# A change to a kernel

A Trainium2 kernel in raw Bass. Each change is traced through the code before it is run; then its result is given, and at the end why.

## The kernel

This version passes the check below. Parts that the changes do not touch are left out, as marked.

~~~python
from contextlib import ExitStack
import concourse.bass as bass
from concourse import mybir
P = 128
F32 = mybir.dt.float32
BF16 = mybir.dt.bfloat16
I32 = mybir.dt.int32
ALU = mybir.AluOpType
ACT = mybir.ActivationFunctionType
AX = mybir.AxisListType.X
DVE = mybir.EngineType.DVE
PE = mybir.EngineType.PE
# ... lines 13 to 26 left out
def gnn(nc, x, src, dst, edge_attr, edge_type, conv_w, attn_l, attn_r, h_bias, gcn_w, gcn_b, cluster,
        eps, ee_w1, ee_b1, ee_w2, ee_b2, w1, b1, g1, be1, w2, b2, g2, be2, w3, b3, bn_g, bn_b,
        gamma, beta, w_l, b_l, w_r, out):
    N, D = x.shape
    E = src.shape[0]
    R, H, _, DH = conv_w.shape
    RH = R * H
    K = gcn_w.shape[1]
# ... lines 35 to 37 left out
    NT = -(-N // P)
    NJ = NT // 2
    NTAIL = N - (NT - 1) * P
    NPAD = NT * P
    LB, LT = 4, 125
    T = LB * LT
    IT = T // 10
    IL = IT // 2
# ... lines 46 to 50 left out
    NB = 20
    NS = T // NB
    HB_ = H * NB
    assert NS * NB == T and R * RW * 2 + 4096 <= 8256
    PAD_DST = 8000.0
# ... lines 56 to 62 stand in the diff
            return ctx.enter_context(nc.sbuf_tensor(name, shape, dt))
        def sem(name):
            return ctx.enter_context(nc.semaphore(name))
        PS = ctx.enter_context(nc.psum_tensor("PS", [P, 8, 512], F32))
        X = sb("X", [P, NT, D])
        SUMS = sb("SUMS", [P, 5, AW])
        SL = sb("SL", [P, 10, D])
        OHB = sb("OHB", [P, 1280])
        AL = sb("AL", [P, 2048])
        BG = sb("BG", [P, 15872])
        DREL = sb("DREL", [P, T + 5])
# ... lines 74 to 79 stand in the diff
        EPSC = sb("EPSC", [P, 1])
        W1A = sb("W1A", [ED + 1, D])
# ... lines 82 to 91 left out
        DG = sb("DG", [P, NT])
        COL = sb("COL", [P, 16])
# ... lines 94 to 96 left out
        QC = sb("QC", [LT, 4, LB])
        QI = sb("QI", [LT, 2, LB], I32)
        ONES = sb("ONES", [P, P])
        ACC, HS = SUMS[:, 0:3, :], SUMS[:, 3:5, :]
        AG = SUMS[:, 1:3, :]
        DEG = SUMS[:, 0, :]
        B2C, B1C, CSUM, CB2, SC2 = COL[:, 0:2], COL[:, 2:4], COL[:, 4:6], COL[:, 6:8], COL[:, 8:9]
        ACF = ACC.rearrange("p a n -> p (a n)")
        HSF = HS.rearrange("p a n -> p (a n)")
        SLF = SL[:, :, :].rearrange("p a n -> p (a n)")
        WALL = ACF[:, 0:4096].rearrange("p (c n) -> p c n", c=2)
        ATT = ACF[:, 4096:8192].rearrange("p (i n) -> p i n", i=2)
# ... lines 109 to 111 left out
        RELQ = HSF[0:LT, 6304:6560].bitcast(BF16)
# ... lines 113 to 115 left out
        DF, SF = (SLF[0:LT, 1536 + 512 * i:2048 + 512 * i] for i in range(2))
# ... lines 117 to 125 left out
        FS, MX, GX = (HSF[0:HB_, 128 + P * i:256 + P * i] for i in range(3))
        ARG, EXS = HSF[0:HB_, 512:513 + P], HSF[0:HB_, 704:705 + P]
# ... lines 128 to 133 stand in the diff
        RB = SA[:, 6144:6784].bitcast(BF16).rearrange("p (h e) -> p h e", h=2)
        QR = SA[0:1, 6784:6784 + T].bitcast(I32)
# ... lines 136 to 140 left out
        HTR = BG[:, 15360:15872].rearrange("p (i c n) -> p i c n", i=2, c=2)
        CSR = AL[:, D:2 * D].rearrange("p (c n) -> p c n", c=2)
# ... lines 143 to 145 left out
        Y = AL[:, 960:960 + NT * K].rearrange("p (t k) -> p t k", k=K)
        HM = [BG[:, 15104:15616], AL[:, 1260:1772], BG[:, 15616:15872]]
        Z = AL[:, 1260:1260 + NT * K].rearrange("p (t k) -> p t k", k=K)
        ZM = AL[:, 1560:1560 + NT]
# ... lines 150 to 153 left out
        SLOTS = [SL, BG[:, 10240:12800].rearrange("p (k n) -> p k n", k=10)]
# ... lines 155 to 158 left out
        HIN = OHB[:, 0:512].rearrange("p (i c n) -> p i c n", i=2, c=2)
        H2R = OHB[:, 512:1024].rearrange("p (i n) -> p i n", i=2)
# ... lines 161 to 167 stand in the diff
            if name not in S:
# ... lines 169 to 177 stand in the diff
        PS_CARRY = PS[0:HB_, 5, 0:2]
        PS_EX = PS[:, 6, 0:HB_]
        PS_RESC = PS[:, 6, 128:131]
# ... lines 181 to 187 stand in the diff
            ins.then_inc(s(name), 1)
            eng.wait_ge(s(name), value)
        def pairs(eng, step=None, per=0):
# ... lines 191 to 207 left out
        def bc(ap, shape):
            return ap.broadcast_to(shape)
        def rows(d, t):
            return d[bass.ds(t * P, P), :]
        block = ctx.enter_context(nc.Block())
        @block.sync
        def _(sp):
            def load(dst_ap, src_ap, name):
                sp.dma_start(dst_ap, src_ap).then_inc(s(name), 16)
            def row(ap, n):
                return ap.partition_broadcast(n)
# ... lines 219 to 233 left out
            sp.wait_ge(s("x_tail_zero"), 1)
            load(X[0:NTAIL, NT - 1, :], x[(NT - 1) * P:N, :], "x_in")
# ... lines 236 to 243 stand in the diff
                load(EW2[:, :, :], ee_w2.rearrange("(c p) n -> p c n", p=P), "small_in")
# ... lines 245 to 250 left out
                for c in range(2):
# ... lines 252 to 258 stand in the diff
            sp.wait_ge(s("rel_out"), 16)
            with sp.Fori(0, IT) as u:
# ... lines 261 to 267 stand in the diff
            for t, a in ((BR[0], b1), (B3R, b3), (GNR, bn_g), (BNR, bn_b)):
                load(t, row(a, P), "mlp_in")
            ea_even = edge_attr[0:EFULL * P, :].rearrange("(v q p) f -> p v q f", q=2, p=P)
            def edge_rows(par, u, last):
                sp.wait_ge(s("ea_used"), IT * par + u + 1)
# ... lines 273 to 279 left out
            sp.wait_ge(s("f0_done"), NT)
# ... lines 281 to 291 left out
            sp.wait_ge(s("agg_ps"), 3 * T + 20)
            load(BR[1], row(b2, P), "mlp_late")
            load(W3S, w3.rearrange("(c p) n -> p c n", p=P), "mlp_late")
            for j in pairs(sp):
                for i in range(2):
                    sp.wait_ge(s(f"h2r_free{i}"), j + 1)
                    load(H2R[:, i, :], rows(h2_d, 2 * j + i), f"h2r_in{i}")
            for i in range(2):
                sp.wait_ge(s(f"m_y{i}"), NJ)
            for w, a in ((0, w_l), (1, w_r)):
# ... lines 302 to 311 stand in the diff
                load(out[5 * q * P:(5 * q + n) * P, :].rearrange("(t p) d -> p t d", p=P), X[:, 5 * q:5 * q + n, :], "out")
            load(out[(NT - 1) * P:N, :], X[0:NTAIL, NT - 1, :], "out")
            sp.wait_ge(s("out"), 16 * (NT // 5 + 1))
            for i in range(2):
                sp.wait_ge(s(f"stage_out{i}"), 16 * NJ)
            sp.wait_ge(s("y_out"), 16)
        @block.gpsimd
        def _(pool):
            step = Steps(pool, s("pool_steps"))
            step(pool.memset(IDENT[:, :], 0.0))
            pool.affine_select(out=IDENT[:, :], in_=IDENT[:, :], compare_op=ALU.not_equal, fill=1.0, base=0,
                               pattern=[[-1, P]], channel_multiplier=1).then_inc(s("const_ready"), 1)
            pool.iota(IOTA[:, :], pattern=[[1, P]], base=0, channel_multiplier=0,
                      allow_small_or_imprecise_dtypes=True).then_inc(s("const_ready"), 1)
            pool.iota(IOTP[:, :], pattern=[[P, 2]], base=0, channel_multiplier=1,
                      allow_small_or_imprecise_dtypes=True).then_inc(s("const_ready"), 1)
            def gather(g, table, width):
                for t in range(T):
                    if t % 5 == 0:
                        pool.wait_ge(s("agg_ps"), T * (g - 1) + t + 5)
                    pool.indirect_dma_start(
                        SLOTS[t // 10 % 2][:, t % 10, 0:width], None, table,
                        bass.IndirectOffsetOnAxis(ap=IDXS[:, t:t + 1], axis=0),
                    ).then_inc(gath[t // 5 % 4], 16)
            def gather_feat(table):
                for t in range(T):
                    if t % 5 == 0 and t >= 3 * NB:
                        pool.wait_ge(s("agg_ps"), t - 3 * NB + 5 + 20)
# ... lines 340 to 342 left out
                    ).then_inc(rows_in[t // NB % 3], 16)
            pool.wait_ge(s("n0_tp"), NT)
            step(pool.memset(SEL, 0.0))
            step(pool.affine_select(out=SEL[:, 0, :], in_=SEL[:, 0, :], compare_op=ALU.not_equal, fill=1.0, base=NB,
                                    pattern=[[-NB, P]], channel_multiplier=1))
            for c in range(2):
                v = SEL[:, 1 + c, :].rearrange("p (h n) -> p h n", h=2)
# ... lines 350 to 357 stand in the diff
            pool.wait_ge(s("y_out"), 16)
            gather(2, y_d, K)
            pool.wait_ge(s("h2_out0"), 16)
            pool.wait_ge(s("h2_out1"), 16)
# ... lines 362 to 373 stand in the diff
            def rstd(l):
# ... lines 375 to 411 left out
            def soft_take(b):
                act.wait_ge(s("ex_ps"), b + 1)
                act.activation(EXT[:, b % 2, :, 1:H + 1].rearrange("p k h -> p h k"),
                               PS_EX.rearrange("p (h k) -> p h k", h=H), ACT.Copy).then_inc(s("ex_sb"), 1)
# ... lines 416 to 429 left out
            for c in range(8):
# ... lines 431 to 437 stand in the diff
                with act.Fori(0, IT) as u:
                    n = IT * par + u
                    act.wait_ge(s("ea_used"), n + 2)
                    act.activation(EAT[0:ED, 0:4, :], PS[0:ED, 2, :].rearrange("p (k n) -> p k n", k=4), ACT.Copy)
                    act.activation(EAT[0:ED, 4, :], PS[0:ED, 6, D:D + P], ACT.Copy).then_inc(s("ea_t"), 1)
                    for q in range(3):
# ... lines 444 to 452 stand in the diff
                act.activation(STRS[q // 5][:, (q % 5) * 4 * P:((q % 5) * 4 + n) * P], PS[0:K, q % 4, 0:n * P],
                               ACT.Copy).then_inc(s("g1_st"), 1)
# ... lines 455 to 487 left out
            for i in range(2):
                act.wait_ge(s(f"m_y{i}"), NJ)
# ... lines 490 to 492 left out
            rstd(4)
# ... lines 494 to 512 stand in the diff
            for bank, q in ((4, 0), (5, 2)):
                for b in range(LB):
# ... lines 515 to 520 left out
            def turn_ring(l, t):
                pe.wait_ge(s(f"n{l}_hr"), t + 1)
                if t >= 4:
# ... lines 524 to 530 stand in the diff
                if t >= 2:
# ... lines 532 to 537 left out
                        last.then_inc(s("elr_ps"), 1)
# ... lines 539 to 545 stand in the diff
                    last = pe.matmul(PS[:, 4 + q, :], HT[:, c, t * P:(t + 1) * P], WALL[:, c, q * 512:(q + 1) * 512],
                                     start=(c == 0), stop=(c == 1))
                last.then_inc(s("tab_ps"), 1)
            def er_half(u, h, qs):
                pe.wait_ge(s("oht_ready"), 2 * u + h + 3)
                pe.wait_ge(s("er_done"), 2 * u + h + 1)
                for k in range(5):
                    o = PS[:, h, k * 3 * RH:(k + 1) * 3 * RH]
                    q = qs[5 * h + k]
                    pe.matmul(o, OHT[:, h, 0, k * P:(k + 1) * P], ERB[:, bass.ds(q, 3 * RH)], start=True, stop=False)
# ... lines 556 to 562 stand in the diff
                if halves * 4 * NT <= n * 2 * IT:
                    u, h = halves // 2, halves % 2
                    if h == 0:
                        _, qs = nc.values_load_multi_w_load_instructions(
                            QR[:, 10 * u:10 * u + 10], engines=[PE], min_val=0, max_val=(NT - 1) * 3 * RH,
                            skip_runtime_bounds_check_because="clamped to the last node tile when it was computed")
# ... lines 569 to 574 stand in the diff
            def soft_ends(b):
# ... lines 576 to 594 left out
            def gat_sum(b, k):
                n = NB * b + k
                bank = AGG_BANKS[n % 4]
# ... lines 598 to 602 left out
                pe.wait_ge(s("added"), n + 7)
                pe.matmul(PS[0:H + 1, bank, 0:P], EXT[:, b % 2, k, :], OH[:, k % 10, :], start=True, stop=True)
# ... lines 605 to 615 stand in the diff
                    if b + 1 < NS and k in SOFT_PE:
                        SOFT_PE[k](b + 1)
                    gat_sum(b, k)
            def edge_sums(g, par=None, beside=None):
# ... lines 620 to 627 left out
                def agg(w, b, k):
                    u = 2 * w + b
                    n = T * (g - 1) + 10 * u + k
                    bank = sum_bank(g, 10 * b + k)
# ... lines 632 to 685 left out
                step_pair(IL - 1, True)
# ... lines 687 to 693 stand in the diff
                n = min(512, AW - 512 * c)
# ... lines 695 to 703 left out
            for t in range(NT + 2):
                if t < NT:
                    turn_ring(1, t)
                if t >= 2:
                    v = t - 2
                    pe.wait_ge(s("n1_ht"), v + 1)
# ... lines 710 to 731 stand in the diff
                        pe.wait_ge(s("g1_st"), q - 3)
# ... lines 733 to 806 left out
            for w in range(2):
# ... lines 808 to 831 stand in the diff
                    pe.wait_ge(s("o_ready"), t - 7)
# ... lines 833 to 837 left out
        def _(dve):
            step = Steps(dve, s("dve_steps"))
            tt, ts, stt, cp = dve.tensor_tensor, dve.tensor_scalar, dve.scalar_tensor_tensor, dve.tensor_copy
            for t, v in ((DI, int(PAD_DST)), (SI, 0), (TI, 0)):
                dve.memset(t, v).then_inc(s("edge_pads"), 1)
            dve.memset(D80[:, NS - 1, :], int(PAD_DST)).then_inc(s("edge_pads"), 1)
            dve.memset(X[:, NT - 1, :], 0.0).then_inc(s("x_tail_zero"), 1)
# ... lines 845 to 847 left out
            v3 = lambda a: a.rearrange("t (b e) -> t b e", b=LB)
# ... lines 849 to 854 left out
            step(ts(QI[:, 1, :], QI[:, 0, :], 7, 7, ALU.logical_shift_right, ALU.logical_shift_left))
# ... lines 856 to 863 stand in the diff
            cp(IDXS[:, :], PS[:, 1, 0:T]).then_inc(s("idx_ready"), 1)
# ... lines 865 to 892 left out
            def norm_scale(l):
                dve.engine_nop().then_inc(s("norm_stats"), 1)
# ... lines 895 to 897 left out
                    .then_inc(s("norm_scale"), 1)
# ... lines 899 to 906 stand in the diff
                    step(dve.tensor_reduce(AW_[:, c, a * RH:(a + 1) * RH],
# ... lines 908 to 914 stand in the diff
# ... lines 915 to 918 left out
            for q in range(4):
# ... lines 920 to 922 left out
                cp(ELS[:, 8 * q:8 * q + n, :], v[:, :, 0, :]).then_inc(s("elr_done"), 1)
# ... lines 924 to 930 stand in the diff
            step(dve.memset(er3[:, NT:NT + 1, :, :], 0.0))
            for a in range(3):
                step(cp(er3[:, 0:NT, a, :], er1))
# ... lines 934 to 940 stand in the diff
# ... lines 941 to 960 left out
            with dve.Fori(0, IT - 1) as u:
                step.enter(u, 2)
# ... lines 963 to 982 stand in the diff
                step(tt(ET.rearrange("p (h k) -> p k h", h=H), RING[:, b % 3, :, D:RW],
                        AL[:, H * NB * b:H * NB * (b + 1)].rearrange("p (k h) -> p k h", h=H), ALU.add))
                stt(out=ET, in0=ET, scalar=0.2, in1=ET, op0=ALU.mult, op1=ALU.max).then_inc(s("e_in"), 1)
# ... lines 986 to 1020 left out
            dve.sem_inc(s("added"), 10)
            SOFT_DVE = {0: soft_in, 3: soft_local, 6: soft_rows, 9: soft_shift}
            for b in range(NS):
                _, base = nc.values_load_multi_w_load_instructions(
                    BASE[:, NB * b:NB * (b + 1)], engines=[DVE], min_val=0, max_val=N,
                    skip_runtime_bounds_check_because="clamped to N when it was computed")
                for k in range(NB):
# ... lines 1028 to 1030 left out
                    if b > 0 and k == 0:
                        dve.wait_ge(s("ex_ps"), b + 1)
                        dve.wait_ge(s("added"), n + 10)
# ... lines 1034 to 1037 left out
                    dve.wait_ge(s("agg_ps"), n + 21)
# ... lines 1039 to 1045 stand in the diff
            dve.wait_ge(s("added"), T + 10)
            def edge_adds(g, par=None, beside=None):
                def one_hot(u, h):
                    k = slice(5 * (h % 2), 5 * (h % 2) + 5)
                    mine(dve, tt(OH[:, k, :], bc(IOTA[:, :].unsqueeze(1), [P, 5, P]),
                                 bc(DREL[:, bass.ds(10 * u + 5 * h, 5)].unsqueeze(2), [P, 5, P]), ALU.is_equal),
                         "oh_ready", oh_count(g, u, h))
                def add(base, bank, part, first, planes, o):
                    a = SUMS[0:part, first:first + planes, bass.ds(base, P)]
                    v = PS[0:part, bank, o:o + planes * P].rearrange("p (a n) -> p a n", a=planes)
                    return tt(a, a, v, ALU.add)
                def step_pair(w, beside=()):
                    for b in range(2):
                        u = 2 * w + b
                        one_hot(u, 1)
                        _, base = nc.values_load_multi_w_load_instructions(
                            BASE[:, bass.ds(10 * u, 10)], engines=[DVE], min_val=0, max_val=N,
                            skip_runtime_bounds_check_because="clamped to N when it was computed")
                        for k in range(10):
                            n = T * (g - 1) + 10 * u + k
                            bank = sum_bank(g, 10 * b + k)
                            hid = par is not None and k % 2 == par
                            dve.wait_ge(s("agg_ps"), n + 21)
                            dve.wait_ge(s("added"), n + 10)
                            if g == 2:
                                last = add(base[k], bank, K, 1, 1, 0)
                                if hid:
                                    last = add(base[k], bank, P, 3, 2, D)
                            else:
                                last = add(base[k], bank, P, 1, 4 if hid else 2, 0)
                            last.then_inc(s("added"), 1)
                            if (b, k) in beside:
                                beside[b, k](w)
                            if k == 6:
                                one_hot(u, 2)
                one_hot(0, 0)
                if beside:
                    with dve.Fori(0, NJ) as w:
                        step_pair(w, beside)
# ... lines 1085 to 1093 stand in the diff
                if t < NT:
# ... lines 1095 to 1108 left out
            for t in range(NT):
# ... lines 1110 to 1138 stand in the diff
                    tt(X[:, t, :], X[:, t, :], PS[:, 4 + t % 4, 0:D], ALU.add).then_inc(s("g1_done"), 1)
# ... lines 1140 to 1217 left out
            with dve.Fori(0, NJ - 1) as j:
                step.enter(j, 4 * 3 + 2 * 7 + 2)
                dense_pair(j, True)
                step.leave(NJ - 1)
# ... lines 1222 to 1253 stand in the diff
                    tt(v[:, 1:3], v[:, 1:3], bc(v[:, 0:1], [P, 2, 5 * P]), ALU.mult).then_inc(s("o_mean"), 1)
                if q >= 1:
                    for t in range(5 * q - 5, 5 * q):
                        dve.wait_ge(s("o_ps"), t + 1)
                        tt(X[:, t, :], X[:, t, :], PS[:, t % 8, 0:D], ALU.add).then_inc(s("o_ready"), 1)
# ... lines 1259 to 1282 left out
~~~

## The check

Each version is built for the chip and then run in the instruction-level simulator with its race detector on. The run must end, and the outputs must be finite and agree with the reference within bounds. A version can fail by a data race, a semaphore race, a deadlock, NaN or inf, wrong values, a read of memory that it has not written, or a refusal by the build. The simulator fills memory that was never written with NaN and refuses most reads of bytes that still belong to an earlier tile.

## Change 1, to the kernel above

~~~diff
--- before.py
+++ after.py
@@ -56,7 +56,9 @@
     feat_d = nc.dram_tensor("feat_d", (NPAD, R * RW), F32).ap()
     y_d = nc.dram_tensor("y_d", (NPAD, K), F32).ap()
     h2_d = nc.dram_tensor("h2_d", (NPAD, D), F32).ap()
-    h3_d = nc.dram_tensor("h3_d", (NPAD, D), F32).ap()
+    AD = 512 + NPAD
+    TR = T - 1
+    a_d = nc.dram_tensor("a_d", (NPAD, AD), BF16).ap()
     rel_d = nc.dram_tensor("rel_d", (T * P,), BF16).ap()
     with ExitStack() as ctx:
         def sb(name, shape, dt=F32):
@@ -74,6 +76,7 @@
         IDXST = sb("IDXST", [P, T], I32)
         IDXS = sb("IDXS", [P, T], I32)
         BASE = sb("BASE", [1, T], I32)
+        VAL = sb("VAL", [P, T], BF16)
         IDENT = sb("IDENT", [P, P])
         IOTA = sb("IOTA", [P, P])
         IOTP = sb("IOTP", [P, 2])
@@ -128,6 +131,12 @@
         SFR, SBR, KF4, KB4 = (HSF[0:1, 896 + 128 * i:896 + 128 * i + H * (NB + 1)] for i in range(4))
         CFB = HSF[0:1, 1408:1408 + 2 * HB_].rearrange("o (i n) -> o i n", i=2)
         RDN = HSF[:, 1600:1600 + NT * H].rearrange("p (t h) -> p t h", h=H)
+        KEY, MULT = HSF[:, 1760:1760 + T], HSF[:, 2260:2260 + T]
+        ZRO = HSF[:, 2816:2816 + AD // 4].bitcast(BF16)
+        TCOL = HSF[:, 4000:4000 + T]
+        IDXA = HSF[:, 4500:4500 + T].bitcast(I32)
+        SAME = HSF[:, 5000:5128].bitcast(BF16).rearrange("p (i n) -> p i n", i=2)
+        BROW = OHB[0:1, 320:320 + T]
         RING = BG[:, 0:3 * NB * RW].rearrange("p (i k n) -> p i k n", i=3, k=NB)
         HT = BG[:, 0:2 * NPAD].rearrange("p (c n) -> p c n", c=2)
         SA = BG[:, 2 * NPAD:15872]
@@ -161,7 +170,13 @@
         WRAW = HSF[:, 0:1024].rearrange("p (w o n) -> p w o n", w=2, o=2)
         WLR = HSF[:, 1024:2048].rearrange("p (w c n) -> p w c n", w=2, c=2)
         HALL = BG[:, 0:NT * D].rearrange("p (t n) -> p t n", n=D)
-        HR3 = AL[:, 0:2 * D].rearrange("p (i n) -> p i n", i=2)
+        HIMID = BG[:, 7680:15360].bitcast(BF16).rearrange("p (t a n) -> p t a n", t=NT, a=2)
+        LO = HSF[:, 2816:2816 + NT * D // 2].bitcast(BF16).rearrange("p (t n) -> p t n", t=NT)
+        REST = OHB[:, :].rearrange("p (t n) -> p t n", t=5)
+        VB = OHB[:, 0:1024].rearrange("p (c n) -> p c n", c=2)
+        AR = [(SLF[:, 512 * k:512 * k + 512] if k < 5 else AL[:, 512 * k - 2560:512 * k - 2048]).bitcast(BF16)
+              for k in range(7)]
+        GROUPS = [(1024 * g, min(1024, AD - 1024 * g)) for g in range(-(-AD // 1024))]
         GMR, BTR, BLR = (HSF[:, 2048 + D * i:2048 + D * (i + 1)] for i in range(3))
         S = {}
         def s(name):
@@ -169,9 +184,16 @@
                 S[name] = sem(name)
             return S[name]
         AGG_BANKS = [0, 1, 3, 7]
-        SAGE_BANKS = [0, 1, 6, 7]
         gath = [sem(f"gathered{k}") for k in range(4)]
         rows_in = [sem(f"rows_in{k}") for k in range(3)]
+        PE_MARKS = {n: i + 1 for i, n in enumerate((
+            "cw_ps", "base_ps", "f0_den", "n1_ps", "cb2_ps", "f1_tp", "w3_ps"))}
+        DVE_MARKS = {n: i + 1 for i, n in enumerate((
+            "relq_ready", "prep_ready", "aw_ready", "er_parts", "er_all", "base_row",
+            "gat_start", "adj_ready", "dg_in", "y_ready", "edge_start", "z_shift",
+            "z_soft"))}
+        landed = [s(n) for n in ("rb_in0", "rb_in1", "stage_out0", "stage_out1", "h2r_in0", "h2r_in1", "ea_in")]
+        before = [16 * IT] * 2 + [16 * NJ] * 4 + [2 * 16 * 2 * IT]
         PS_E = PS[0:HB_, 2, 0:P]
         PS_IOTA = PS[:, 2, P:2 * P]
         PS_FIRST, PS_LAST = (PS[0:1, 4, i * H * (NB + 1):(i + 1) * H * (NB + 1)] for i in range(2))
@@ -181,7 +203,7 @@
         def gathered(eng, g, w, b, h):
             eng.wait_ge(gath[2 * b + h], 5 * 16 * (IL * (g - 2) + w + 1))
         def sum_bank(g, t):
-            return (SAGE_BANKS if g == 4 else AGG_BANKS)[t % 4]
+            return AGG_BANKS[t % 4]
         def oh_count(g, u, h):
             return (2 * IT + 1) * (g - 1) + 2 * u + h + 1
         def mine(eng, ins, name, value):
@@ -236,8 +258,8 @@
             for c in range(2):
                 load(WALL[:, c, :].rearrange("p (r d) -> p r d", r=RH),
                      conv_w.rearrange("r h i d -> i (r h) d")[c * P:(c + 1) * P], "conv_in")
-            load(ATT[:, 0, :], row(attn_l.rearrange("r h d -> (r h d)"), P), "attn_in")
-            load(ATT[:, 1, :], row(attn_r.rearrange("r h d -> (r h d)"), P), "attn_in")
+            load(ATT[:, 0, :], row(attn_l.rearrange("r h d -> (r h d)"), P), "conv_in")
+            load(ATT[:, 1, :], row(attn_r.rearrange("r h d -> (r h d)"), P), "conv_in")
             with nc.allow_non_contiguous_dma(reason="small weight columns"):
                 load(W1A[0:ED, :], ee_w1, "small_in")
                 load(W1A[ED:ED + 1, :], ee_b1.rearrange("(o n) -> o n", o=1), "small_in")
@@ -252,7 +274,7 @@
                     load(ZR[:, 0, c * K:(c + 1) * K], cluster.rearrange("k (c p) -> c p k", p=P)[c], "small_in")
                 for i, a in enumerate((g1, be1, g2, be2)):
                     load(COL8[:, i, :], a.rearrange("(c p) -> p c", p=P), "small_in")
-            sp.wait_ge(s("relq_ready"), 1)
+            sp.wait_ge(s("dve_mark"), DVE_MARKS["relq_ready"])
             load(rel_d.rearrange("(b t e) -> t b e", b=LB, e=P), RELQ.rearrange("t (b e) -> t b e", b=LB), "rel_out")
             sp.wait_ge(s("n0_tp"), NT)
             load(HB, row(h_bias, P), "hb_in")
@@ -261,7 +283,11 @@
                 for h in range(2):
                     sp.wait_ge(s("oht_ready"), 2 * u + h + 1)
                     load(RB[:, h, :], rel_d[bass.ds((10 * u + 5 * h) * P, 5 * P)].partition_broadcast(P), f"rb_in{h}")
-            sp.wait_ge(s("y_ready"), 1)
+            sp.wait_ge(s("zero_ready"), 1)
+            for t in range(NT):
+                sp.wait_ge(s("agg_ps"), 20 + 15 * t)
+                load(rows(a_d, t).rearrange("p (a n) -> p a n", a=2), bc(ZRO.unsqueeze(1), [P, 2, AD // 2]), "a_zero")
+            sp.wait_ge(s("dve_mark"), DVE_MARKS["y_ready"])
             load(y_d.rearrange("(t p) k -> p t k", p=P), Y, "y_out")
             load(W1S, w1.rearrange("(c p) n -> p c n", p=P), "mlp_in")
             load(W2S, w2.rearrange("(c p) n -> p c n", p=P), "mlp_in")
@@ -302,10 +328,15 @@
                 load(WRAW[:, w, :, :], a.rearrange("(o p) n -> p o n", p=P), "l3_in")
             for t, a in ((GMR, gamma), (BTR, beta), (BLR, b_l)):
                 load(t, row(a, P), "l3_in")
-            for q in range(NT // 5):
-                sp.wait_ge(s("h3_rows"), q + 1)
-                load(h3_d[5 * q * P:5 * (q + 1) * P, :].rearrange("(t p) d -> p t d", p=P), HALL[:, 5 * q:5 * q + 5, :],
-                     "h3_out")
+            for i in range(2):
+                sp.wait_ge(s(f"h2r_free{i}"), NJ + 1)
+            sp.wait_ge(s("a_set"), 16 * TR)
+            for g, (c0, w) in enumerate(GROUPS):
+                for t in range(NT):
+                    n = NT * g + t
+                    if n >= len(AR):
+                        sp.wait_ge(s("a_used"), n - len(AR) + 1)
+                    sp.dma_start(AR[n % len(AR)][:, 0:w], a_d[t * P:(t + 1) * P, c0:c0 + w])                        .then_inc(landed[n % len(AR)], 16)
             for q in range(NT // 5):
                 sp.wait_ge(s("o_ready"), 5 * q + 5)
                 n = 5 if q < NT // 5 - 1 else 4
@@ -350,8 +381,10 @@
                 step(pool.affine_select(out=v, in_=v, compare_op=ALU.not_equal, fill=1.0, base=-2 * NB * c,
                                         pattern=[[-NB, 2], [0, DH]], channel_multiplier=1))
             pool.memset(EXT, 1.0).then_inc(s("sel_ready"), 1)
+            pool.wait_ge(s("dve_mark"), DVE_MARKS["er_all"])
+            step(pool.iota(TCOL, pattern=[[1, T]], base=0, channel_multiplier=0, allow_small_or_imprecise_dtypes=True))
+            pool.memset(ZRO, 0.0).then_inc(s("zero_ready"), 1)
             pool.wait_ge(s("idx_ready"), 2)
-            pool.wait_ge(s("er_all"), 1)
             for i in range(2):
                 pool.wait_ge(s(f"stage_out{i}"), 16 * NJ)
             gather_feat(feat_d.rearrange("n (r d) -> (n r) d", r=R))
@@ -362,12 +395,17 @@
             pool.wait_ge(s("h2_out2"), 16 * (NT // 5 - 2))
             pool.wait_ge(s("n2_tp"), NT)
             gather(3, h2_d, D)
+            pool.wait_ge(s("a_zero"), 16 * NT)
+            pool.wait_ge(s("dve_mark"), DVE_MARKS["adj_ready"])
+            for t in range(TR):
+                pool.indirect_dma_start(
+                    a_d.rearrange("n (w o) -> (n w) o", o=1), bass.IndirectOffsetOnAxis(ap=IDXST[:, t:t + 1], axis=0),
+                    VAL[:, t:t + 1], None,
+                ).then_inc(s("a_set"), 16)
             for i in range(2):
                 pool.wait_ge(s(f"m_y{i}"), NJ)
                 pool.wait_ge(s(f"m_hin{i}"), NJ)
             pool.memset(AG, 0.0).then_inc(s("acc_zero"), 1)
-            pool.wait_ge(s("h3_out"), 16 * (NT // 5))
-            gather(4, h3_d, D)
         @block.scalar
         def _(act):
             step = Steps(act, s("act_steps"))
@@ -431,7 +469,7 @@
                 act.wait_ge(s("deg_ps"), c + 1)
                 n = min(512, AW - 512 * c)
                 act.activation(DEG[:, 512 * c:512 * c + n], PS[:, 4 + c % 4, 0:n], ACT.Copy).then_inc(s("deg_sb"), 1)
-            act.wait_ge(s("dg_in"), 1)
+            act.wait_ge(s("dve_mark"), DVE_MARKS["dg_in"])
             act.activation(DG[:, :], DG[:, :], ACT.Sqrt, bias=1.0).then_inc(s("dg_sqrt"), 1)
             norm_ring(1)
             def edge_hidden(par):
@@ -444,9 +482,9 @@
                         act.wait_ge(s("hid_ps"), 3 * n + q + 1)
                         act.activation(HM[q], PS[:, 4 + q, 0:512 if q < 2 else D], ACT.Relu).then_inc(s("hid_ready"), 1)
             edge_hidden(0)
-            act.wait_ge(s("z_shift"), 1)
+            act.wait_ge(s("dve_mark"), DVE_MARKS["z_shift"])
             act.activation(Z, Z, ACT.Exp).then_inc(s("z_exp"), 1)
-            act.wait_ge(s("z_soft"), 1)
+            act.wait_ge(s("dve_mark"), DVE_MARKS["z_soft"])
             for q in range(-(-NT // 4)):
                 n = min(4, NT - 4 * q)
                 act.wait_ge(s("g1_tp"), q + 1)
@@ -494,19 +532,33 @@
             for t in range(NT):
                 act.activation(HALL[:, t, :], HALL[:, t, :], ACT.Identity, scale=RS[:, t:t + 1],
                                bias=NBI[:, t:t + 1]).then_inc(s("n3_z"), 1)
-            act.wait_ge(s("h3_rows"), NT // 5)
-            with act.Fori(0, NJ) as j:
-                for i in range(2):
-                    t = 2 * j + i
-                    act.wait_ge(s("n3_tp"), t + 1)
-                    act.activation(HR3[:, i, :], HALL[:, bass.ds(t, 1), :], ACT.Copy).then_inc(s("n3_hr"), 1)
+            def split_cast(q, part, name, n):
+                act.wait_ge(s(name), n)
+                v = slice(5 * q, 5 * q + 5)
+                act.activation(LO[:, v, :] if part == 2 else HIMID[:, v, part, :], HALL[:, v, :] if part == 0 else REST,
+                               ACT.Copy).then_inc(s("split"), 1)
+            def self_columns(t):
+                act.wait_ge(s("n3_tp"), t + 1)
+                if t >= 2:
+                    act.wait_ge(s("n3_ps"), t - 1)
+                act.activation(HTR[:, t % 2, :, :].rearrange("p c n -> p (c n)"), PS[:, 4 + t % 2, 0:D],
+                               ACT.Copy).then_inc(s("n3_ht"), 1)
+            split_cast(0, 0, "h3_rows", 1)
+            split_cast(0, 1, "rest", 1)
+            split_cast(0, 2, "rest", 2)
+            for t in range(NT):
+                self_columns(t)
+                q = t // 5 + 1
+                if q < NT // 5 and t % 5 < 3:
+                    k = t % 5
+                    split_cast(q, k, "rest" if k else "h3_rows", 2 * q + k if k else q + 1)
         @block.tensor
         def _(pe):
             def turn(out_ap, in_ap, k):
                 return pe.transpose(out_ap, in_ap, IDENT[0:k, 0:k])
             pe.sem_inc(s("agg_ps"), 20)
             pe.wait_ge(s("const_ready"), 3)
-            pe.wait_ge(s("prep_ready"), 1)
+            pe.wait_ge(s("dve_mark"), DVE_MARKS["prep_ready"])
             for bank, a in enumerate((RELF, SF, STF, TF)):
                 for b in range(LB):
                     last = turn(PS[:, bank, b * LT:(b + 1) * LT], a[:, b * P:(b + 1) * P], LT)
@@ -524,7 +576,7 @@
                     pe.wait_ge(s(f"n{l}_ht"), t - 3)
                 turn(PS[:, t % 4, 0:P], ring(l, t)[:, 0:P], P)
                 turn(PS[:, t % 4, P:D], ring(l, t)[:, P:D], P).then_inc(s(f"n{l}_tp"), 1)
-            pe.wait_ge(s("aw_ready"), 1)
+            pe.wait_ge(s("dve_mark"), DVE_MARKS["aw_ready"])
             for t in range(NT + 2):
                 if t < NT:
                     turn_ring(0, t)
@@ -539,7 +591,7 @@
             pe.wait_ge(s("elr_done"), 2 * 4)
             for c in range(2):
                 last = pe.matmul(PS[:, 6, 0:K], CSR[:, c, :], GW[:, c, :], start=(c == 0), stop=(c == 1))
-            last.then_inc(s("cw_ps"), 1)
+            last.then_inc(s("pe_mark"), 1)
             def table_part(t, q):
                 pe.wait_ge(s("tab_free"), 4 * t + q + 1)
                 for c in range(2):
@@ -556,7 +608,7 @@
                     last = pe.matmul(o, OHT[:, h, 1, k * P:(k + 1) * P], ERB[:, bass.ds(q + 3 * RH, 3 * RH)],
                                      start=False, stop=True)
                 last.then_inc(s("er_ps"), 1)
-            pe.wait_ge(s("er_parts"), 1)
+            pe.wait_ge(s("dve_mark"), DVE_MARKS["er_parts"])
             halves = 0
             for n in range(4 * NT):
                 table_part(n // 4, n % 4)
@@ -569,6 +621,8 @@
                     er_half(u, h, qs)
                     halves += 1
             assert halves == 2 * IT
+            pe.wait_ge(s("dve_mark"), DVE_MARKS["base_row"])
+            pe.matmul(PS[:, 3, 0:T], ONES[0:1, :], BROW, start=True, stop=True).then_inc(s("pe_mark"), 1)
             def soft_turn(b):
                 pe.wait_ge(s("e_in"), b + 1)
                 turn(PS_E, ET, P).then_inc(s("e_ps"), 1)
@@ -605,11 +659,11 @@
                 for c in range(2):
                     last = pe.matmul(PS[:, bank, (c + 1) * P:(c + 2) * P], RING[:, b % 3, k, c * P:(c + 1) * P],
                                      OH[:, k % 10, :], start=True, stop=True)
-                last.then_inc(s("agg_ps"), 1)
+                turn(PS[:, bank, 3 * P:4 * P], bc(KEY[:, n:n + 1], [P, P]), P).then_inc(s("agg_ps"), 1)
             pe.wait_ge(s("sel_ready"), 1)
             for part in (soft_turn, soft_ends, soft_carry, soft_back):
                 part(0)
-            pe.wait_ge(s("gat_start"), 1)
+            pe.wait_ge(s("dve_mark"), DVE_MARKS["gat_start"])
             SOFT_PE = {2: soft_turn, 5: soft_ends, 8: soft_carry, 15: soft_back}
             for b in range(NS):
                 for k in range(NB):
@@ -687,7 +741,7 @@
             pe.wait_ge(s("added"), T + 10)
             for t in range(NT):
                 last = turn(PS[:, 2, (H + 1) * t:(H + 1) * (t + 1)], SUMS[0:H + 1, 0, t * P:(t + 1) * P], H + 1)
-            last.then_inc(s("f0_den"), 1)
+            last.then_inc(s("pe_mark"), 1)
             for c in range(8):
                 if c >= 4:
                     pe.wait_ge(s("deg_sb"), c - 3)
@@ -710,22 +764,22 @@
                     for c in range(2):
                         last = pe.matmul(PS[:, 4, v * K:(v + 1) * K], HT[:, c, v * P:(v + 1) * P], GW[:, c, :],
                                          start=(c == 0), stop=(c == 1))
-            last.then_inc(s("n1_ps"), 1)
+            last.then_inc(s("pe_mark"), 1)
             pe.sem_inc(s("ea_used"), 1)
             pe.wait_ge(s("b1_relu"), 1)
             for f in range(2):
                 for c in range(2):
                     last = pe.matmul(PS[:, 6, f:f + 1], EW2[:, c, f * P:(f + 1) * P], B1C[:, c:c + 1],
                                      start=(c == 0), stop=(c == 1))
-            last.then_inc(s("cb2_ps"), 1)
-            pe.wait_ge(s("edge_start"), 1)
+            last.then_inc(s("pe_mark"), 1)
+            pe.wait_ge(s("dve_mark"), DVE_MARKS["edge_start"])
             edge_sums(2, par=0)
             pe.wait_ge(s("added"), 2 * T + 10)
             for t in range(NT):
                 last = turn(PS[:, 0, t * K:(t + 1) * K], ACC[0:K, 1, t * P:(t + 1) * P], K)
-            last.then_inc(s("f1_tp"), 1)
+            last.then_inc(s("pe_mark"), 1)
             NQ = -(-NT // 4)
-            pe.wait_ge(s("z_soft"), 1)
+            pe.wait_ge(s("dve_mark"), DVE_MARKS["z_soft"])
             for q in range(NQ + 1):
                 if q < NQ:
                     if q >= 4:
@@ -808,24 +862,49 @@
                 for c in range(2):
                     for o in range(2):
                         last = turn(PS[:, 2 + w, (2 * c + o) * P:(2 * c + o + 1) * P], WRAW[:, w, o, c * P:(c + 1) * P], P)
-            last.then_inc(s("w3_ps"), 1)
-            pe.sem_inc(s("n3_tp"), 2)
+            last.then_inc(s("pe_mark"), 1)
             pe.wait_ge(s("w3_sb"), 2)
-            def self_turn(j):
-                for i in range(2):
-                    pe.wait_ge(s("n3_hr"), 2 * j + i + 1)
-                    pe.nop(nofuse=True)
-                    turn(PS[:, 2 + i, 0:P], HR3[:, i, 0:P], P)
-                    turn(PS[:, 2 + i, P:D], HR3[:, i, P:D], P).then_inc(s("n3_tp"), 1)
-            def self_product(j):
-                for i in range(2):
-                    pe.wait_ge(s("n3_ht"), 2 * j + i + 1)
-                    pe.wait_ge(s("n3_done"), 2 * j + i + 1)
+            def self_turn(t):
+                pe.wait_ge(s("h3_rows"), t // 5 + 1)
+                if t >= 2:
+                    pe.wait_ge(s("n3_ht"), t - 1)
+                for c in range(2):
+                    last = turn(PS[:, 4 + t % 2, c * P:(c + 1) * P], HALL[:, t, c * P:(c + 1) * P], P)
+                last.then_inc(s("n3_tp"), 1)
+            def self_product(t):
+                pe.wait_ge(s("n3_ht"), t + 1)
+                if t >= 2:
+                    pe.wait_ge(s("n3_done"), t - 1)
+                for c in range(2):
+                    last = pe.matmul(PS[:, 6 + t % 2, 0:D], HTR[:, t % 2, c, :], WLR[:, 1, c, :],
+                                     start=(c == 0), stop=(c == 1))
+                last.then_inc(s("n3_ps"), 1)
+            def adjacent(g, t):
+                n, w = NT * g + t, GROUPS[g][1]
+                slot = AR[n % len(AR)]
+                if g == 0 and t % 5 == 0:
+                    pe.wait_ge(s("split"), 3 * (t // 5) + 3)
+                if g >= 1 and t == 0:
+                    pe.wait_ge(s("d_free"), g - 1)
+                    pe.wait_ge(s("n3_done"), NT)
+                k = n % len(AR)
+                pe.wait_ge(landed[k], before[k] + 16 * (n // len(AR) + 1))
+                for part in range(3):
                     for c in range(2):
-                        last = pe.matmul(PS[:, 4 + i, 0:D], HTR[:, i, c, :], WLR[:, 1, c, :],
-                                         start=(c == 0), stop=(c == 1))
-                    last.then_inc(s("n3_ps"), 1)
-            edge_sums(4, beside={(0, 3): self_turn, (0, 8): self_product})
+                        lhs = LO[:, t, c * P:(c + 1) * P] if part == 2 else HIMID[:, t, part, c * P:(c + 1) * P]
+                        for o in range(0, w, 512):
+                            m = min(512, w - o)
+                            last = pe.matmul(PS[:, 4 * (g % 2) + 2 * c + o // 512, 0:m], lhs, slot[:, o:o + m],
+                                             start=(t == 0 and part == 0), stop=(t == NT - 1 and part == 2))
+                last.then_inc(s("a_used"), 1)
+            for t in range(NT):
+                self_turn(t)
+                adjacent(0, t)
+                self_product(t)
+            for g in range(1, len(GROUPS)):
+                for t in range(NT):
+                    adjacent(g, t)
+            pe.wait_ge(s("d_free"), len(GROUPS))
             for t in range(NT):
                 pe.wait_ge(s("o_mean"), t // 5 + 1)
                 if t >= 8:
@@ -856,8 +935,8 @@
             step(cp(QC[:, 1, :], QI[:, 1, :]))
             step(ts(QC[:, 2, :], QC[:, 1, :], 3.0 * RH / P, None, ALU.mult))
             step(tt(v3(RELF), v3(DF), bc(QC[:, 0, :].unsqueeze(2), [LT, LB, P]), ALU.subtract))
-            tt(v3(RELQ), v3(DF), bc(QC[:, 1, :].unsqueeze(2), [LT, LB, P]), ALU.subtract).then_inc(s("relq_ready"), 1)
-            dve.engine_nop().then_inc(s("prep_ready"), 1)
+            tt(v3(RELQ), v3(DF), bc(QC[:, 1, :].unsqueeze(2), [LT, LB, P]), ALU.subtract).then_inc(s("dve_mark"), 1)
+            dve.engine_nop().then_inc(s("dve_mark"), 1)
             dve.wait_ge(s("prep_t"), 1)
             dve.wait_ge(s("const_ready"), 3)
             cp(IDXST[:, :], PS[:, 2, 0:T]).then_inc(s("idx_ready"), 1)
@@ -899,8 +978,8 @@
             dve.wait_ge(s("x_in"), 32)
             row_stats()
             norm_scale(0)
-            dve.wait_ge(s("conv_in"), 32)
-            dve.wait_ge(s("attn_in"), 32)
+            dve.wait_ge(s("conv_in"), 64)
+            dve.wait_ge(s("conv_in"), 64)
             for c in range(2):
                 for a in range(2):
                     step(tt(HT[:, 0, 0:R * D], WALL[:, c, :], ATT[:, a, :], ALU.mult))
@@ -908,7 +987,7 @@
                                            HT[:, 0, 0:R * D].rearrange("p (r d) -> p r d", d=DH), AX, ALU.add))
             dve.wait_ge(s("small_in"), 16 * 15)
             step(dve.tensor_reduce(CSUM, ZR[:, 0, 0:2 * K].rearrange("p (c k) -> p c k", c=2), AX, ALU.add))
-            cp(CSR, bc(CSUM.unsqueeze(2), [P, 2, P])).then_inc(s("aw_ready"), 1)
+            cp(CSR, bc(CSUM.unsqueeze(2), [P, 2, P])).then_inc(s("dve_mark"), 1)
             def take_turned(l, t):
                 dve.wait_ge(s(f"n{l}_tp"), t + 1)
                 cp(HT[:, :, t * P:(t + 1) * P], PS[:, t % 4, 0:D].rearrange("p (c n) -> p c n", c=2))\
@@ -924,7 +1003,7 @@
                 cp(ER.rearrange("p (t r) -> p t r", r=RH)[:, 8 * q:8 * q + n, :], v[:, :, 1, :])\
                     .then_inc(s("elr_done"), 1)
             dve.wait_ge(s("elr_done"), 2 * 4)
-            dve.wait_ge(s("cw_ps"), 1)
+            dve.wait_ge(s("pe_mark"), PE_MARKS["cw_ps"])
             cp(CW[:, :], PS[:, 6, 0:K]).then_inc(s("tab_free"), 4)
             er3 = ERB.rearrange("p (t a r) -> p t a r", a=3, r=RH)
             er1 = ER.rearrange("p (t r) -> p t r", r=RH)
@@ -934,7 +1013,7 @@
                 if a < 2:
                     step(tt(er1, er1, er3[:, 0:NT, a, :], ALU.subtract))
             step(cp(PS[:, 2, 0:2], IOTP[:, :]))
-            dve.engine_nop().then_inc(s("er_parts"), 1)
+            dve.engine_nop().then_inc(s("dve_mark"), 1)
             dve.sem_inc(s("oht_ready"), 2)
             dve.sem_inc(s("er_done"), 2)
             def dst_one_hot(u, h):
@@ -963,20 +1042,30 @@
                 er_step(u, True)
                 step.leave(IT - 1)
             er_step(IT - 1, False)
-            dve.engine_nop().then_inc(s("er_all"), 1)
+            dve.engine_nop().then_inc(s("dve_mark"), 1)
             dve.wait_ge(s("dst_in"), 16 * 3 * H)
             step(dve.memset(CONT, 0.0))
             step(tt(CONT[:, :, 1:P], D80[:, :, 1:P], D80[:, :, 0:P - 1], ALU.is_equal))
             ts(CONT, CONT, BIG, -BIG, ALU.mult, ALU.add).then_inc(s("cont_ready"), 1)
             dve.wait_ge(s("cont_ready"), 1)
             dve.wait_ge(s("hb_in"), 16)
+            cp(BROW, BASE[:, :]).then_inc(s("dve_mark"), 1)
+            step(stt(out=KEY, in0=IDXS[:, :], scalar=4096.0, in1=DREL[:, 0:T], op0=ALU.mult, op1=ALU.add))
             step(tt(X[:, :, :], X[:, :, :], bc(HB.unsqueeze(1), [P, NT, D]), ALU.add))
+            dve.wait_ge(s("pe_mark"), PE_MARKS["base_ps"])
+            step(tt(MULT, PS[:, 3, 0:T], DREL[:, 0:T], ALU.add))
+            step(ts(MULT, MULT, float(N), 512.0, ALU.min, ALU.add))
+            dve.wait_ge(s("zero_ready"), 1)
+            step(tt(TCOL, TCOL, MULT, ALU.subtract))
+            step(stt(out=TCOL, in0=DREL[:, 0:T], scalar=0.0, in1=TCOL, op0=ALU.is_equal, op1=ALU.mult))
+            step(tt(MULT, MULT, TCOL, ALU.add))
+            step(stt(out=IDXA, in0=IDXS[:, :], scalar=float(AD), in1=MULT, op0=ALU.mult, op1=ALU.add))
             dve.wait_ge(s("tab_free"), 4 * NT + 4)
             step(dve.memset(PS[:, 0:2, 0:P], 0.0))
             step(dve.memset(PS[:, 3:8:4, 0:P], 0.0))
             step(dve.memset(PS[0:1, 4, 0:2 * H * (NB + 1)], -BIG))
-            cp(PS_IOTA, IOTA[:, :]).then_inc(s("gat_start"), 1)
-            dve.wait_ge(s("gat_start"), 1)
+            cp(PS_IOTA, IOTA[:, :]).then_inc(s("dve_mark"), 1)
+            dve.wait_ge(s("dve_mark"), DVE_MARKS["gat_start"])
             h3 = lambda a: a.rearrange("o (h k) -> o h k", h=H)
             def soft_in(b):
                 dve.wait_ge(rows_in[b % 3], 16 * NB * (b // 3 + 1))
@@ -1039,7 +1128,8 @@
                     a = SUMS[:, 0:3, bass.ds(base[k], P)]
                     add = tt(a, a, PS[:, AGG_BANKS[n % 4], 0:3 * P].rearrange("p (a n) -> p a n", a=3), ALU.add)
                     add._wait_ge(s("added"), n + 10)
-                    add.then_inc(s("added"), 1)
+                    ts(SAME[:, n % 2, :], PS[:, AGG_BANKS[n % 4], 3 * P:4 * P], KEY[:, n:n + 1], 0.0, ALU.is_equal, ALU.add,
+                       accum_out=MULT[:, n:n + 1]).then_inc(s("added"), 1)
                     if k % 10 == 6 and n // 5 + 1 < T // 5:
                         gat_one_hot(n // 5 + 1)
             dve.sem_inc(s("oh_ready"), 1)
@@ -1085,9 +1175,11 @@
                 with dve.Fori(NJ if beside else 0, IL) as w:
                     step_pair(w)
                 dve.wait_ge(s("added"), T * g + 10)
-            dve.wait_ge(s("f0_den"), 1)
+            step(cp(VAL[:, :], MULT))
+            cp(IDXST[:, :], IDXA).then_inc(s("dve_mark"), 1)
+            dve.wait_ge(s("pe_mark"), PE_MARKS["f0_den"])
             den = PS[:, 2, 0:NT * (H + 1)].rearrange("p (t c) -> p t c", t=NT)
-            cp(DG[:, :], den[:, :, 0]).then_inc(s("dg_in"), 1)
+            cp(DG[:, :], den[:, :, 0]).then_inc(s("dve_mark"), 1)
             step(ts(RDN, den[:, :, 1:H + 1], 1e-30, None, ALU.max))
             step(dve.reciprocal(RDN, RDN))
             for t in range(NT + 1):
@@ -1110,29 +1202,30 @@
                 take_turned(1, t)
                 tt(X[:, t, :], X[:, t, :], SL[:, t % 10, :], ALU.add).then_inc(s("n1_used"), 1)
             dve.wait_ge(s("n1_used"), NT)
-            dve.wait_ge(s("n1_ps"), 1)
+            dve.wait_ge(s("pe_mark"), PE_MARKS["n1_ps"])
             step(tt(Y, PS[:, 4, 0:NT * K].rearrange("p (t k) -> p t k", k=K), bc(CW[:, :].unsqueeze(1), [P, NT, K]),
                     ALU.add))
-            tt(Y, Y, bc(DG[:, :].unsqueeze(2), [P, NT, K]), ALU.mult).then_inc(s("y_ready"), 1)
-            dve.wait_ge(s("y_ready"), 1)
+            tt(Y, Y, bc(DG[:, :].unsqueeze(2), [P, NT, K]), ALU.mult).then_inc(s("dve_mark"), 1)
+            dve.wait_ge(s("dve_mark"), DVE_MARKS["y_ready"])
             step(dve.memset(ACC[0:K, 1, :], 0.0))
+            dve.wait_ge(s("a_zero"), 16 * NT)
             step(dve.memset(HS, 0.0))
             step(dve.memset(EAT[ED:ED + 1, :], 1.0))
-            dve.wait_ge(s("cb2_ps"), 1)
+            dve.wait_ge(s("pe_mark"), PE_MARKS["cb2_ps"])
             step(tt(CB2, PS[:, 6, 0:2], B2C, ALU.add))
             step(ts(SC2, SC2, 2.0, None, ALU.add))
-            dve.sem_inc(s("edge_start"), 1)
+            dve.sem_inc(s("dve_mark"), 1)
             edge_adds(2, par=0)
-            dve.wait_ge(s("f1_tp"), 1)
+            dve.wait_ge(s("pe_mark"), PE_MARKS["f1_tp"])
             step(tt(Z, PS[:, 0, 0:NT * K].rearrange("p (t k) -> p t k", k=K), Y, ALU.add))
             step(tt(Z, Z, bc(DG[:, :].unsqueeze(2), [P, NT, K]), ALU.mult))
             step(tt(Z, Z, bc(GB[:, :].unsqueeze(1), [P, NT, K]), ALU.add))
             step(dve.tensor_reduce(ZM, Z, AX, ALU.max))
-            tt(Z, Z, bc(ZM.unsqueeze(2), [P, NT, K]), ALU.subtract).then_inc(s("z_shift"), 1)
+            tt(Z, Z, bc(ZM.unsqueeze(2), [P, NT, K]), ALU.subtract).then_inc(s("dve_mark"), 1)
             dve.wait_ge(s("z_exp"), 1)
             step(dve.tensor_reduce(ZM, Z, AX, ALU.add))
             step(dve.reciprocal(ZM, ZM))
-            tt(Z, Z, bc(ZM.unsqueeze(2), [P, NT, K]), ALU.mult).then_inc(s("z_soft"), 1)
+            tt(Z, Z, bc(ZM.unsqueeze(2), [P, NT, K]), ALU.mult).then_inc(s("dve_mark"), 1)
             for t in range(NT + 1):
                 if t < NT:
                     dve.wait_ge(s("g1_mm"), t + 1)
@@ -1222,32 +1315,61 @@
             dense_pair(NJ - 1, False)
             row_stats()
             norm_scale(3)
-            dve.wait_ge(s("w3_ps"), 1)
+            dve.wait_ge(s("pe_mark"), PE_MARKS["w3_ps"])
             for w in range(2):
                 cp(WLR[:, w, :, :].rearrange("p c n -> p (c n)"), PS[:, 2 + w, :]).then_inc(s("w3_sb"), 1)
             row_stats(HALL, "n3_in")
             norm_scale(4)
-            for q in range(NT // 5):
+            def h3_rows(q):
                 dve.wait_ge(s("n3_z"), 5 * q + 5)
                 v = HALL[:, 5 * q:5 * q + 5, :]
                 step(tt(v, v, bc(GMR.unsqueeze(1), [P, 5, D]), ALU.mult))
                 step(tt(v, v, bc(BTR.unsqueeze(1), [P, 5, D]), ALU.add))
                 mine(dve, ts(v, v, 0.0, None, ALU.max), "h3_rows", q + 1)
+            def split_rest(q, part):
+                v = slice(5 * q, 5 * q + 5)
+                dve.wait_ge(s("split"), 3 * q + part)
+                if part == 1:
+                    mine(dve, tt(REST, HALL[:, v, :], HIMID[:, v, 0, :], ALU.subtract), "rest", 2 * q + 1)
+                else:
+                    mine(dve, tt(REST, REST, HIMID[:, v, 1, :], ALU.subtract), "rest", 2 * q + 2)
+            def self_add(t):
+                dve.wait_ge(s("n3_ps"), t + 1)
+                mine(dve, tt(X[:, t, :], X[:, t, :], PS[:, 6 + t % 2, 0:D], ALU.add), "n3_done", t + 1)
+                step(tt(X[:, t, :], X[:, t, :], BLR, ALU.add))
+            h3_rows(0)
+            h3_rows(1)
+            split_rest(0, 1)
+            split_rest(0, 2)
+            for q in range(NT // 5):
+                for k in range(5):
+                    self_add(5 * q + k)
+                    if k == 0 and q + 2 < NT // 5:
+                        h3_rows(q + 2)
+                    if k in (1, 2) and q + 1 < NT // 5:
+                        split_rest(q + 1, k)
             dve.wait_ge(s("acc_zero"), 2)
-            dve.sem_inc(s("n3_done"), 2)
-            def self_columns(j):
-                for i in range(2):
-                    t = 2 * j + i
-                    dve.wait_ge(s("n3_tp"), t + 3)
-                    mine(dve, cp(HTR[:, i, :, :], PS[:, 2 + i, 0:D].rearrange("p (c n) -> p c n", c=2)), "n3_ht", t + 1)
-            def self_add(j):
-                for i in range(2):
-                    t = 2 * j + i
-                    dve.wait_ge(s("n3_ps"), t + 1)
-                    xt = X[:, bass.ds(t, 1), :].rearrange("p a d -> p (a d)")
-                    mine(dve, tt(xt, xt, PS[:, 4 + i, 0:D], ALU.add), "n3_done", t + 3)
-                    mine(dve, tt(xt, xt, BLR, ALU.add), "n3_x", t + 1)
-            edge_adds(4, beside={(0, 5): self_columns, (1, 2): self_add})
+            dve.wait_ge(s("split"), 3 * NT // 5)
+            for g, (c0, w) in enumerate(GROUPS):
+                dve.wait_ge(s("a_used"), NT * (g + 1))
+                v = PS[:, 4 * (g % 2):4 * (g % 2) + 4, :].rearrange("p (c a) n -> p c (a n)", c=2)
+                if g == 0:
+                    step(cp(VB, v[:, :, 0:512]))
+                    step(tt(AG[:, :, 0:512], AG[:, :, 0:512], v[:, :, 512:1024], ALU.add))
+                    dve.engine_nop().then_inc(s("d_free"), 1)
+                    for b in range(NS):
+                        _, base = nc.values_load_multi_w_load_instructions(
+                            BASE[:, NB * b:NB * (b + 1)], engines=[DVE], min_val=0, max_val=N,
+                            skip_runtime_bounds_check_because="clamped to N when it was computed")
+                        for k in range(NB):
+                            n = NB * b + k
+                            if n < TR:
+                                a = AG[:, :, bass.ds(base[k], 1)]
+                                step(tt(a, a, VB[:, :, n:n + 1], ALU.add))
+                else:
+                    a = AG[:, :, c0 - 512:c0 - 512 + w]
+                    step(tt(a, a, v[:, :, 0:w], ALU.add))
+                    dve.engine_nop().then_inc(s("d_free"), 1)
             for q in range(NT // 5 + 1):
                 if q < NT // 5:
                     v = ACC[:, :, 5 * q * P:5 * (q + 1) * P]
~~~

### Trace

1. The diff, in order.
 - DRAM `h3_d` goes. `a_d` (NPAD, 512+NPAD) bf16 and TR = T-1 come.
 - New buffer VAL. New views in HS: KEY, MULT, ZRO, TCOL, IDXA, SAME. BROW is in OHB.
 - HR3 goes. HIMID (BG), LO (HSF), REST and VB (OHB), AR (SL, AL) and GROUPS come.
 - `pe_mark` and `dve_mark` replace single-use semaphores. `landed` reuses seven old ones.
 - `attn_in` is merged into `conv_in`.
 - SP zeroes `a_d` and later streams it.
 - Pool makes TCOL and ZRO, then scatters VAL. `gather(4)` goes.
 - PE adds a base broadcast in bank 3, a KEY transpose in each aggregation bank, and dense products.
 - DVE computes indices and multiplicities, splits HALL, and adds the groups.
 - ACT does the casts and self columns.

2. Sizes. `HIMID = BG[:, 7680:15360]` has 15360 bf16 elements, which equals NT*2*256 for NT = 30, so NPAD = 3840 and AD = 4352. GROUPS is four widths of 1024 and one of 256. The name D80 together with HB_ = H*20 gives H = 4. T = 500, so TR = 499.
 - KEY is 1760:2260 and MULT 2260:2760.
 - ZRO is 2816:3904, with 2176 bf16 = AD//2.
 - TCOL is 4000:4500, IDXA 4500:5000, SAME 5000:5128.
 - RDN ends at 1720 and CFB at 1568, so the printed views are disjoint. Some HSF views are left out. VAL adds 1000 bytes, and the total cannot be formed.

3. Are the marks in program order? The DVE increments run: RELQ 1, nop 2, CSR 3, er parts 4, er all 5, BROW 6, PS_IOTA 7, IDXST 8, DG 9, Y 10, `sem_inc` 11, Z shift 12, Z soft 13. The table agrees. The `sem_inc` for 11 follows a waited `step`, so it cannot overtake. PE runs: cw 1, base 2, f0_den 3, n1 4, cb2 5, f1 6, w3 7, which also agrees. Each mark has one producing engine. The Trainium skill's TensorE page states that matmuls complete in program order, which covers `pe_mark`. `conv_in` gets four loads, and DVE waits for 64. A partial count is never taken there.

4. Base broadcast. `cp(BROW, BASE)` converts int to fp32 on partition 0. PE waits for mark 6 and multiplies `ONES[0:1, :]` by [1, 500] into bank 3. That is 500 fp32 within 512. Table products use banks 4-7 and er halves use 0-1. DVE waits `base_ps` (2) before it reads bank 3, and memsets the bank later. Could DVE starve PE? PE gets there after tables and er halves, and the printed DVE er steps are complete before BROW. No cycle is printed. A one-hot in OHB comes after this in the printed order.

5. Index arithmetic. MULT = min(base+DREL, N)+512. TCOL = t - MULT is kept where DREL == 0, so those edges get column t and the others 512+dst. IDXA = src*4352 + column, at most 3840*4352-1 = 16,711,679, below 2^24, so fp32 is exact. Can two tiles name the same element? With tiles sorted by destination, a node shared with an earlier tile is relative 0 in the later tile and gets its own column. Duplicates in one tile carry one equal multiplicity, so whichever write lands is right. Pads of the partial tile fall in row 0, column 512+N, outside real outputs. KEY for pads is 8000-base; equality with src 1 would need dst 3904, beyond NPAD. This closes.

6. Multiplicity. In `gat_sum` the transpose writes cols 384:512 of the aggregation bank and carries `agg_ps`. PE waits `added >= n+7`: for n = 4 that is 11, given only once tile 0's `ts` completes. DVE waits `agg_ps n+21`, adds the first 384 columns, then `ts` compares and accumulates into MULT[:, n]. For n = 499 the wait is 520, which is 20+500. SAME[n%2] is reused behind `added n+10`. MULT is fp32 and counts to 128 are exact in bf16 VAL. IDXA was computed before `gat_start`, with waited steps, so overwriting MULT is safe.

7. Zeroing. Pool waits `er_all`, writes TCOL with a step, then memsets ZRO and increments `zero_ready`. SP waits for it, and `agg_ps` 20..455, all reachable. Pool waits `a_zero` 480 before scattering, and DVE waits 480 before `memset(HS)`. DVE copies IDXA to IDXST (mark 8) after all feature gathers landed through `rows_in` and were used. Pool waits for mark 8. SP waits `a_set` 16*499 = 7984, the full total, before reading `a_d`. The scatters are mutually unordered; step 5 shows distinct elements between different DMAs. Whether a checker takes them by real address is not printed.

8. `landed`. rb_in starts at 16*50 from the printed IT loop, and h2r_in at 16*NJ from the pair loop. stage_out at 16*NJ matches Pool's wait. ea_in is 3200, which needs two loads for each of 100 trips; those lines are left out. AR n and n+7 share a semaphore, but SP waits `a_used` n+1 before issuing n+7, and PE increments that after having waited for n's full count. No two in-flight DMAs share one.

9. Handshake of the split.
 - First trips: DVE does rows 0 and 1. ACT casts part 0 (split 1), DVE rest 1, ACT split 2, DVE rest 2, ACT split 3. PE `adjacent(0,0)` needs split 3, then product 0 needs `n3_ht` 1 from ACT. It moves.
 - At t = 1, DVE `split_rest(1,1)` needs split 4, given by ACT after column 0. ACT then casts on rest 3.
 - At t = 2, rest 4 needs split 5 and self_add(2). ACT does column 2 before waiting for rest 4, so PE can finish product 2. It moves.
 - PE at t = 5 needs split 6, given by ACT after t = 2.
 - Last: q = 5 casts end in t = 20..22, split 18, and DVE's final wait is 3*30//5 = 18.
 
 REST is rewritten only after the earlier cast (split 3q+1 or 3q+2). HTR slot t%2 is rewritten after `n3_ps` t-1.

10. Banks. Self turns use 4/5, products 6/7, group 0 uses 0-3. Turn t waits `n3_ht` t-1, and product t waits `n3_done` t-1. Group 1 takes 4-7 after `n3_done` 30, group 2 takes 0-3 after d_free 1, group 3 waits 2, group 4 waits 3. DVE's waited reads precede each `d_free`. w3 reads of 2/3 are closed by `w3_sb` 2. Accumulation starts once per bank, at t = 0 part 0, and the interleaved starts hit other banks, so no has_written bit is cleared midway. The final products wait d_free 5. The operands of `adjacent` are bf16 against bf16.

11. Result columns. Group 0: VB takes columns 0-511 and AG[0:512] adds 512-1023. Column n < 499 is added at base[n] with a step each. Group 4 lands at 3584:3840. `acc_zero` 2 precedes all AG adds. The tile left out, 499, must be all padding, and E is not printed.

12. AR lifetimes. SP loads SL and AL[0:1024] after m_y, h2r_free NJ+1 and a_set, earlier than HR3 was written. Is a bias row or a `row_stats` scratch living there? Those views are left out and do not decide it. `LO` 2816:6656 starts after BLR ends at 2816.

13. Weighing. No printed line yields a certain fault. The riskiest new access is the scatter into `a_d` followed by streaming, closed by `sp.wait_ge(s("a_set"), 16 * TR)`. Residual risk lies in hidden views of AL/SL/HSF and in the unordered scatters. The forecast is a pass.

Verdict before the run: it passes the check (chance of passing: 68 in 100).

### Result

The version passed the check.

## Why change 1 passed

A near version failed with a data race:

~~~text
RaceCondition: Single-core race (core 0)
WRITE(SUMS) without proper synchronization with prior op READ(SUMS) that updates a_zero to 480, but this WRITE only waited on a_zero >= 0. The prior op is SDMA packets on HWDGE queue of SP (qSPDynamicHW) engines 0,1,2,3,4,5,6,7,8,9,10,11,12,13,14,15 (#172 on engine 0).
Prior Instruction I-190 :  SP DMACopy wait:S[agg_ps]>=455 out=[dt.bfloat16@a_d_set+16154624:[[2176, 256], [1, 1], [1, 2176]]] in=[dt.bfloat16@SUMS_set+28912:[[38800, 128], [0, 2], [1, 2176]]] queue=qSPDynamicHW mode=Copy oob_is_err=True cce_op=AluOpType.bypass single_packet=False ant_dge_precooked=False  update:S[a_zero]+=16
[cut]
~~~

From that version to this one:

~~~diff
--- before.py
+++ after.py
@@ -193,6 +193,6 @@
             "gat_start", "adj_ready", "dg_in", "y_ready", "edge_start", "z_shift",
             "z_soft"))}
-        landed = gath + rows_in
-        before = [5 * 16 * 2 * IL] * 4 + [16 * NB * len(range(k, NS, 3)) for k in range(3)]
+        landed = [s(n) for n in ("rb_in0", "rb_in1", "stage_out0", "stage_out1", "h2r_in0", "h2r_in1", "ea_in")]
+        before = [16 * IT] * 2 + [16 * NJ] * 4 + [2 * 16 * 2 * IT]
         PS_E = PS[0:HB_, 2, 0:P]
         PS_IOTA = PS[:, 2, P:2 * P]
@@ -329,4 +329,6 @@
             for t, a in ((GMR, gamma), (BTR, beta), (BLR, b_l)):
                 load(t, row(a, P), "l3_in")
+            for i in range(2):
+                sp.wait_ge(s(f"h2r_free{i}"), NJ + 1)
             sp.wait_ge(s("a_set"), 16 * TR)
             for g, (c0, w) in enumerate(GROUPS):
@@ -1207,4 +1209,5 @@
             dve.wait_ge(s("dve_mark"), DVE_MARKS["y_ready"])
             step(dve.memset(ACC[0:K, 1, :], 0.0))
+            dve.wait_ge(s("a_zero"), 16 * NT)
             step(dve.memset(HS, 0.0))
             step(dve.memset(EAT[ED:ED + 1, :], 1.0))
~~~

The easiest place to break is the life of ZRO. It is a view of HS, `HSF[:, 2816:2816 + AD // 4]`, and SP reads it by DMA in 30 loads into `a_d`. The last is issued at `agg_ps` >= 455 (20 + 15*29). Later DVE runs `step(dve.memset(HS, 0.0))`, which overwrites all of HS. The wait on `agg_ps` only gates when a load is issued. It does not show that the load has finished reading.

The near version lacked `dve.wait_ge(s("a_zero"), 16 * NT)`. Its message names the read by I-190 of SUMS at 28912, in bf16 elements: 2*(3*3880 + 2816) = 28912, which is ZRO. It says that the SUMS write "only waited on a_zero >= 0". The write is not named, but is likely the HS memset. Pool's own wait for 480 stands after `gather(3, h2_d, D)`, so it does not cover DVE.

The added wait asks for 16*30 = 480, every increment of all 30 loads. The rule comes from the message, and the Trainium skill's DMA page agrees: only the full count shows that a DMA is done. The scatter has its own full wait, `sp.wait_ge(s("a_set"), 16 * TR)`, 7984.

The trace in hindsight. Step 7 decided it: it quoted DVE's wait for 480 before `memset(HS)`. It did not say that the wait protects the DMA's read of ZRO, and step 13 named the scatter into `a_d` as riskiest, while the near run shows that a later write over ZRO needed its own wait on `a_zero`. Step 2 is too broad where it calls the printed views disjoint: WLR (1024:2048) overlaps KEY, GMR, BTR and BLR (2048:2816) overlap MULT, and LO (2816:6656) overlaps ZRO. Those are shared by lifetime, not by address. The pass settles for the simulator the doubt in step 7 about unordered scatters, and those in step 12 about hidden views of AL and SL. Step 8's 3200 for `ea_in` and step 11's all-padding tile 499 rested on left-out lines; the check passed with them. Chip behaviour: not run.

To carry over. When a change places a DMA source inside a buffer that another engine later clears, check that this engine waits for the full completion count of every such DMA, itself or through an engine that has waited for it and that it then waits for, not only for the event that let it issue.
